# A change to a kernel

A Trainium2 kernel in raw Bass. Each change is traced through the code before it is run; then its result is given, and at the end why.

## The inputs

The reference program's inputs, by name, type and shape:

~~~text
x: float32 [6250, 256]
src: int32 [200000]
dst: int32 [200000]
edge_attr_64: float32 [200000, 64]
edge_weight: float32 [200000]
L0_gnn_weight: float32 [256, 256]
L0_gnn_attn_l: float32 [4, 64]
L0_gnn_attn_r: float32 [4, 64]
L1_gnn_ln_g: float32 [256]
L1_gnn_ln_b: float32 [256]
L1_gnn_Wq: float32 [256, 256]
L1_gnn_bq: float32 [256]
L1_gnn_Wk: float32 [256, 256]
L1_gnn_bk: float32 [256]
L1_gnn_Wv: float32 [256, 256]
L1_gnn_bv: float32 [256]
L1_gnn_Wo: float32 [256, 256]
L1_gnn_bo: float32 [256]
L1_gnn_Wdk: float32 [256, 64]
L1_gnn_bdk: float32 [256]
L1_gnn_Wdv: float32 [256, 64]
L1_gnn_bdv: float32 [256]
~~~

## The kernel

This version passes the check below. Parts that the changes do not touch are left out, as marked.

~~~python
import math
from contextlib import ExitStack
import concourse.bass as bass
from concourse import mybir
P = 128
F32 = mybir.dt.float32
F32R = mybir.dt.float32r
BF16 = mybir.dt.bfloat16
I32 = mybir.dt.int32
U32 = mybir.dt.uint32
ALU = mybir.AluOpType
ACT = mybir.ActivationFunctionType
AX = mybir.AxisListType
EPS = 1e-5
BIASED = 20
SLOPE = 0.01
CUTOFF = 5.0
H = 256
HEADS = 4
DH = H // HEADS
R = 64
LOT = 10
GROUP = 4
SPAN = P * GROUP
BLOCK_TILES = 16
BLOCK = P * BLOCK_TILES
def gnn_kernel(nc, x, x_turned, src_tiles, dst_tiles, edge_weight_tiles, src_first, dst_first, attr_groups, n_edges,
               weight, attn_l, attn_r, ln_g, ln_b, wqkv_t, bqkv, wo_t, bo, wd_t, bd, out):
    N = x.shape[0]
    BLOCKS = src_tiles.shape[1] // BLOCK_TILES
    TILES = -(-N // P)
    NP = (TILES + 1) * P
    FULL, REST = N // P, N % P
    TAB = H + 2 * HEADS
    SPARE_TILES, SPARE_ROWS = divmod(BLOCKS * BLOCK - n_edges, P)
    assert SPARE_TILES <= BLOCKS
    xt_tab = nc.dram_tensor("xt_tab", (TILES * P, TAB), F32, kind="Internal").ap()
    left_tab = nc.dram_tensor("left_tab", (TILES * P, HEADS), F32, kind="Internal").ap()
    q_tab = nc.dram_tensor("q_tab", (NP, 2 * H), F32, kind="Internal").ap()
    kv_tab = nc.dram_tensor("kv_tab", (TILES * P, 2 * H), F32, kind="Internal").ap()
    sum_tab = nc.dram_tensor("sum_tab", (NP, H), F32, kind="Internal").ap()
    with ExitStack() as top:
        def keep(name, shape, dt):
            return top.enter_context(nc.sbuf_tensor(name, shape, dt))
# ... lines 45 to 68 left out
        with nc.cleanup_on_exit(), ExitStack() as ctx:
            def sb(name, shape, dt):
                return ctx.enter_context(nc.sbuf_tensor(name, shape, dt))
            def psum(name, shape, dt):
                return ctx.enter_context(nc.psum_tensor(name, shape, dt))
            def sem(name):
                return nc.alloc_semaphore(name=name)
# ... lines 76 to 78 left out
            SLOTS = 6
# ... lines 80 to 118 left out
            PAIRS = range(0, TILES, 2)
            LOTS = LOT // 2
            stored = [sem(f"stored{j}") for j in range(LOTS)]
            projected, projected_copied = sem("projected"), sem("projected_copied")
            with nc.Block() as block:
                @block.sync
                def _(sp):
                    def load(i):
                        part = pieces[i]
                        first, end = part[0] * P, min((part[-1] + 1) * P, N)
                        sp.dma_start(x_t[:, :, first:end], x_turned[:, first:end].rearrange("(k p) n -> p k n", p=P)).then_inc(landed[i], 16)
# ... lines 130 to 156 left out
                def _(pool):
# ... lines 158 to 182 left out
                    pool.wait_ge(small_landed, 16 * 4)
                    nc.gpsimd.tensor_scalar(bo_half[:], bo_rep[:], half_one[:], no_shift[:], ALU.mult, ALU.add).then_inc(half_ready, 1)
                    pool.wait_ge(half_ready, 1)
                @block.scalar
                def _(act):
                    nc.scalar.preload_act_table(ACT.Sin)
                    def copy_projected(t):
                        act.wait_ge(projected, t + 1)
                        if t >= LOT:
                            act.wait_ge(stored[t % LOT // 2], 32 * (t // LOT))
                        nc.scalar.copy(xt_out[:, t % LOT, :], xt_ps[:, t % SLOTS, 0:TAB]).then_inc(projected_copied, 1)
                    def round_weights():
                        act.wait_ge(wd_landed, 64)
                        nc.scalar.copy(wd_hi_lo[:], wd_raw[:]).then_inc(wd_rounded, 1)
                        nc.scalar.copy(wd_bias[0:R, :], wd_raw[0:R, :]).then_inc(wd_rounded, 1)
                        nc.scalar.copy(wd_bias[R:P, :], bd_raw[R:P, :]).then_inc(wd_rounded, 1)
                    def sine():
                        act.wait_ge(angle_ready, 1)
                        nc.scalar.activation(dist[:], wrapped[:], ACT.Sin, bias=half_pi[:], scale=-math.pi / CUTOFF).then_inc(sine_ready, 1)
# ... lines 202 to 209 left out
                    def bias_products():
                        pe.wait_ge(b_ready, 1)
                        pe.wait_ge(bias_landed, 32)
                        for part, (a, b) in enumerate(((0, 512), (512, 768))):
                            for k in range(2):
                                last = nc.tensor.matmul(bias_ps[part][:, 0:b - a], b_wide[:, k, :], wqkv[:, k, a:b], start=(k == 0), stop=(k == 1))
                            last.then_inc(bias_done, 1)
# ... lines 217 to 230 left out
                def _(dve):
                    count = [0]
                    def then(ins):
                        count[0] += 1
                        ins.then_inc(dve_step, 1)
                        dve.wait_ge(dve_step, count[0])
# ... lines 237 to 265 left out
                    then(nc.vector.tensor_reduce(ends[:, 0, :], by_block, AX.X, ALU.min))
                    nc.vector.tensor_scalar(ends[:, 0, :], ends[:, 0, :], -1.0, None, ALU.mult).then_inc(ends_ready, 1)
                    dve.wait_ge(ends_ready, 2)
                    if SPARE_TILES:
# ... lines 270 to 280 left out
                    then(nc.vector.tensor_scalar(wrapped[:], wrapped[:], -CUTOFF, None, ALU.add))
                    nc.vector.scalar_tensor_tensor(out=wrapped[:], in0=wrapped[:], scalar=-1.0, in1=wrapped[:], op0=ALU.mult, op1=ALU.max).then_inc(angle_ready, 1)
                    dve.wait_ge(bias_done, 2)
                    nc.vector.scalar_tensor_tensor(out=every_row[:, 0:512], in0=bqkv_rep[:, 0:512], scalar=1.0 / H, in1=bias_ps[0][:], op0=ALU.mult, op1=ALU.add)
# ... lines 285 to 306 left out
                    then(nc.vector.tensor_scalar(dist[:], dist[:], -0.5, 0.5, ALU.mult, ALU.add))
                    nc.vector.tensor_tensor(cut[:], cut[:], dist[:], ALU.mult)
        layer0(nc, dict(
            x=x, x_sb=x_sb, ident=ident, wqkv=wqkv, bo_half=bo_half, first_idx=first_idx,
# ... lines 311 to 317 left out
class Scope:
    def __init__(self, nc, ctx, prefix):
        self.nc, self.ctx, self.prefix = nc, ctx, prefix
    def sb(self, name, shape, dt):
        return self.ctx.enter_context(self.nc.sbuf_tensor(self.prefix + name, shape, dt))
    def psum(self, name, shape, dt):
        return self.ctx.enter_context(self.nc.psum_tensor(self.prefix + name, shape, dt))
    def sem(self, name):
        return self.nc.alloc_semaphore(name=self.prefix + name)
    def sems(self, name, n):
        return [self.sem(f"{name}{j}") for j in range(n)]
def layer0(nc, shared):
# ... lines 330 to 332 left out
    C = 5
    HEAD = (2, 3, 3, 4)
    EARLY = len(HEAD)
    LATER, LAST = divmod(TILES - sum(HEAD), C)
    SIZES = HEAD + (C,) * LATER + ((LAST,) if LAST else ())
    CHUNKS = len(SIZES)
    STARTS = [sum(SIZES[:g]) for g in range(CHUNKS)]
    assert sum(SIZES) == TILES
    CHUNK_OF = [g for g in range(CHUNKS) for _ in range(SIZES[g])]
    RING = 2 * C
    DST_RING = 3 * C
    OUT = 6
    SLOTS = 3
    with nc.cleanup_on_exit(), ExitStack() as ctx:
        scope = Scope(nc, ctx, "l0_")
        sb, psum, sem, sems = scope.sb, scope.psum, scope.sem, scope.sems
        by_src = sb("by_src", [P, TILES, HEADS], F32)
        by_dst = sb("by_dst", [P, DST_RING, TAB], F32)
# ... lines 351 to 374 left out
        turned_ps = psum("turned_ps", [P, 2, 512], F32)
        q_ps = psum("q_ps", [P, SLOTS, 512], F32)
        kv_ps = psum("kv_ps", [P, SLOTS, 2 * H], F32)
        src_landed, dst_landed, x_landed = sems("src_landed", CHUNKS), sems("dst_landed", CHUNKS), sems("x_landed", CHUNKS)
        scored, leaked, topped, centred, exped, totalled, inverted, alpha_ready = (
            sem(n) for n in ("scored", "leaked", "topped", "centred", "exped", "totalled", "inverted", "alpha_ready"))
# ... lines 381 to 385 left out
        turned, turned_copied, q_done, kv_done, q_high, q_low, kv_copied = (
            sem(n) for n in ("turned", "turned_copied", "q_done", "kv_done", "q_high", "q_low", "kv_copied"))
        q_stored, kv_stored = sems("q_stored", OUT), sems("kv_stored", OUT)
        ones_ready, biased = sem("ones_ready"), sem("biased")
        def chunk(g):
            return range(STARTS[g], STARTS[g] + SIZES[g]) if 0 <= g < CHUNKS else range(0)
        def rows(t):
            return slice(t * P, (t + 1) * P)
        zeroed = sem("zeroed")
        blank = [range(a, min(a + 2, TILES + 1)) for a in range(0, TILES + 1, 2)]
        def x_loads(g):
            return len({(t + 1) * P <= x.shape[0] for t in chunk(g)})
        with nc.Block() as block:
            @block.gpsimd
            def _(pool):
# ... lines 401 to 409 left out
                for g in range(CHUNKS):
                    for i, t in enumerate(chunk(g)):
                        pool.wait_ge(normed_ready, t + 1)
                        nc.gpsimd.tensor_scalar(x_sb[:, t, :], x_sb[:, t, :], rstd[:, g, 0, i:i + 1], shift[:, g, 0, i:i + 1],
                                                ALU.mult, ALU.add).then_inc(x1_ready, 1)
                        if t >= TILES - BIASED // 2:
                            first = 2 * (t - TILES + BIASED // 2)
                            pool.wait_ge(x1_ready, first + 2)
                            for u in (first, first + 1):
                                nc.gpsimd.tensor_tensor(x_sb[:, u, :], x_sb[:, u, :], bo_half[:], ALU.add).then_inc(biased, 1)
                pool.wait_ge(x1_ready, TILES)
                pool.wait_ge(biased, BIASED)
            @block.sync
            def _(sp):
# ... lines 424 to 431 left out
                for t in range(TILES):
                    sp.wait_ge(kv_copied, t + 1)
                    sp.dma_start(kv_tab[rows(t), :], kv_out[:, t % OUT, :]).then_inc(kv_stored[t % OUT], 16)
                    sp.wait_ge(q_low, t + 1)
                    sp.dma_start(q_tab[rows(t), :], q_out[:, t % OUT, :].bitcast(F32)).then_inc(q_stored[t % OUT], 16)
                    if t + len(blank) >= TILES:
                        part = blank[t + len(blank) - TILES]
# ... lines 439 to 445 left out
            def _(pe):
                def turn_tile(t):
                    pe.wait_ge(normed_ready, t + 1)
                    if t >= 2:
                        pe.wait_ge(turned_copied, t - 1)
                    for k in range(2):
                        last = nc.tensor.transpose(turned_ps[:, t % 2, k * P:(k + 1) * P], normed[:, t % RING, k * P:(k + 1) * P], ident[:])
                    last.then_inc(turned, 1)
                for t in range(TILES):
# ... lines 455 to 462 left out
                    for k in range(2):
                        last = nc.tensor.matmul(q_ps[:, t % SLOTS, 0:H], normed_t[:, t % SLOTS, k * P:(k + 1) * P], wqkv[:, k, 0:H],
                                                start=(k == 0), stop=(k == 1))
                    last.then_inc(q_done, 1)
# ... lines 467 to 473 left out
            def _(act):
                def copy_turned(t):
                    act.wait_ge(turned, t + 1)
                    if t >= SLOTS:
                        act.wait_ge(kv_done, t - SLOTS + 1)
                    nc.scalar.activation(normed_t[:, t % SLOTS, :], turned_ps[:, t % 2, 0:H], ACT.Identity, bias=ones[:]).then_inc(turned_copied, 1)
                def round_q(t):
                    act.wait_ge(q_done, t + 1)
                    if t >= OUT:
                        act.wait_ge(q_stored[t % OUT], 16 * (t // OUT))
                    nc.scalar.copy(q_out[:, t % OUT, 0:H], q_ps[:, t % SLOTS, 0:H]).then_inc(q_high, 1)
                def copy_kv(t):
                    act.wait_ge(kv_done, t + 1)
                    if t >= OUT:
                        act.wait_ge(kv_stored[t % OUT], 16 * (t // OUT))
                    nc.scalar.copy(kv_out[:, t % OUT, :], kv_ps[:, t % SLOTS, :]).then_inc(kv_copied, 1)
                def evacuate(t):
                    if 0 <= t < TILES:
                        copy_turned(t)
                    if 0 <= t - 2 < TILES:
                        round_q(t - 2)
                        copy_kv(t - 2)
                def probabilities(g):
                    act.wait_ge(centred, g + 1)
                    if g >= 2:
                        act.wait_ge(alpha_ready, g - 1)
                    nc.scalar.activation(prob[:, g % 2, 0:SIZES[g], :], score[:, g % 2, 0:SIZES[g], :], ACT.Exp).then_inc(exped, 1)
                def root(g):
                    act.wait_ge(inverse_ready, g + 1)
                    nc.scalar.activation(rstd[:, g, :, 0:SIZES[g]], inverse[:, g, :, 0:SIZES[g]], ACT.Sqrt).then_inc(rstd_ready, 1)
                def second_norm(g, i):
                    t = STARTS[g] + i
                    if i == 0:
                        act.wait_ge(shift_ready, g + 1)
                    if t >= RING:
                        act.wait_ge(turned, t - RING + 1)
                    nc.scalar.activation(normed[:, t % RING, :], x_sb[:, t, :], ACT.Identity,
                                         bias=shift[:, g, 1, i:i + 1], scale=rstd[:, g, 1, i:i + 1]).then_inc(normed_ready, 1)
# ... lines 512 to 536 left out
            def _(dve):
                def low_q(t):
                    if 0 <= t < TILES:
                        dve.wait_ge(q_high, t + 1)
                        if t >= OUT:
                            dve.wait_ge(q_stored[t % OUT], 16 * (t // OUT))
                        nc.vector.tensor_tensor(q_out[:, t % OUT, H:2 * H], q_ps[:, t % SLOTS, 0:H], q_out[:, t % OUT, 0:H], ALU.subtract).then_inc(q_low, 1)
                def queries(tiles):
                    for t in tiles:
                        low_q(t - 3)
                def scores(g):
# ... lines 548 to 553 left out
                    while at < n:
                        t = STARTS[g] + at
                        first = t % DST_RING
                        m = min(n - at, DST_RING - first)
                        last = nc.vector.tensor_tensor(score[:, s, at:at + m, :], by_src[:, t:t + m, :], by_dst[:, first:first + m, H + HEADS:], ALU.add)
                        at += m
                    last.then_inc(scored, 1)
                    dve.wait_ge(scored, g + 1)
                    nc.vector.scalar_tensor_tensor(out=leaky[:, s, 0:n, :], in0=score[:, s, 0:n, :], scalar=SLOPE, in1=score[:, s, 0:n, :],
                                                   op0=ALU.mult, op1=ALU.max).then_inc(leaked, 1)
                def centre(g):
                    s, n = g % 2, SIZES[g]
                    dve.wait_ge(leaked, g + 1)
                    nc.vector.tensor_reduce(top_score[:, s, 0:n], leaky[:, s, 0:n, :], AX.X, ALU.max).then_inc(topped, 1)
                    dve.wait_ge(topped, g + 1)
                    nc.vector.tensor_tensor(score[:, s, 0:n, :], leaky[:, s, 0:n, :], top_score[:, s, 0:n].unsqueeze(2).broadcast_to([P, n, HEADS]),
                                            ALU.subtract).then_inc(centred, 1)
                def alphas(g):
                    s, n = g % 2, SIZES[g]
                    dve.wait_ge(exped, g + 1)
                    nc.vector.tensor_reduce(total[:, s, 0:n], prob[:, s, 0:n, :], AX.X, ALU.add).then_inc(totalled, 1)
                    dve.wait_ge(totalled, g + 1)
                    nc.vector.reciprocal(inverted_total[:, s, 0:n], total[:, s, 0:n]).then_inc(inverted, 1)
                    dve.wait_ge(inverted, g + 1)
                    nc.vector.tensor_tensor(alpha[:, s, 0:n, :], prob[:, s, 0:n, :], inverted_total[:, s, 0:n].unsqueeze(2).broadcast_to([P, n, HEADS]),
                                            ALU.mult).then_inc(alpha_ready, 1)
                def mix(g, meanwhile):
                    n = SIZES[g]
                    for i in range(n + 5):
                        if i < n:
# ... lines 584 to 586 left out
                            nc.vector.tensor_tensor(weighed[:, t % 3, :].rearrange("p (h d) -> p h d", h=HEADS),
                                                    by_dst[:, t % DST_RING, 0:H].rearrange("p (h d) -> p h d", h=HEADS),
                                                    alpha[:, g % 2, i, :].unsqueeze(2).broadcast_to([P, HEADS, DH]), ALU.mult).then_inc(weighed_ready, 1)
                        if 0 <= i - 1 < n:
                            t = STARTS[g] + i - 1
                            dve.wait_ge(weighed_ready, t + 1)
                            nc.vector.tensor_tensor(halved[:, t % 3, :], weighed[:, t % 3, 0:2 * DH], weighed[:, t % 3, 2 * DH:], ALU.add).then_inc(halved_ready, 1)
                        if 0 <= i - 2 < n:
                            t = STARTS[g] + i - 2
                            dve.wait_ge(halved_ready, t + 1)
                            nc.vector.tensor_tensor(mixed[:, t % 3, :], halved[:, t % 3, 0:DH], halved[:, t % 3, DH:], ALU.add).then_inc(mixed_ready, 1)
                        if 0 <= i - 3 < n:
                            t = STARTS[g] + i - 3
# ... lines 600 to 602 left out
                            nc.vector.tensor_tensor(x_sb[:, t, :].rearrange("p (h d) -> p h d", h=HEADS),
                                                    x_sb[:, t, :].rearrange("p (h d) -> p h d", h=HEADS),
                                                    mixed[:, t % 3, :].unsqueeze(1).broadcast_to([P, HEADS, DH]), ALU.add).then_inc(sum_ready, 1)
                        if 0 <= i - 4 < n:
                            t = STARTS[g] + i - 4
# ... lines 608 to 619 left out
                def invert(g):
                    n = SIZES[g]
                    dve.wait_ge(var_ready, g + 1)
                    nc.vector.tensor_scalar(padded_var[:, g, 0:n], mean_var[:, g, 0:n, 1], EPS, None, ALU.add).then_inc(padded, 1)
                    dve.wait_ge(padded, g + 1)
                    nc.vector.reciprocal(inverse[:, g, 0, 0:n], padded_var[:, g, 0:n]).then_inc(first_inverse, 1)
                    dve.wait_ge(first_inverse, g + 1)
                    nc.vector.tensor_tensor(unit_var[:, g, 0:n], mean_var[:, g, 0:n, 1], inverse[:, g, 0, 0:n], ALU.mult).then_inc(unit_ready, 1)
                    dve.wait_ge(unit_ready, g + 1)
                    nc.vector.tensor_scalar(padded_unit[:, g, 0:n], unit_var[:, g, 0:n], EPS, None, ALU.add).then_inc(unit_padded, 1)
                    dve.wait_ge(unit_padded, g + 1)
                    nc.vector.reciprocal(unit_inverse[:, g, 0:n], padded_unit[:, g, 0:n]).then_inc(unit_inverted, 1)
                    dve.wait_ge(unit_inverted, g + 1)
                    nc.vector.tensor_tensor(inverse[:, g, 1, 0:n], inverse[:, g, 0, 0:n], unit_inverse[:, g, 0:n], ALU.mult).then_inc(inverse_ready, 1)
                def shifts(g):
                    n = SIZES[g]
                    dve.wait_ge(rstd_ready, g + 1)
                    nc.vector.scalar_tensor_tensor(out=shift[:, g, :, 0:n], in0=mean_var[:, g, 0:n, 0].unsqueeze(1).broadcast_to([P, 2, n]), scalar=-1.0,
                                                   in1=rstd[:, g, :, 0:n], op0=ALU.mult, op1=ALU.mult).then_inc(shift_ready, 1)
                nc.vector.memset(ones[:], 1.0).then_inc(ones_ready, 1)
                late = []
                for g in range(CHUNKS + 1):
# ... lines 642 to 650 left out
                    if g < CHUNKS:
# ... lines 652 to 654 left out
                        if g < EARLY:
                            scores(g + 1)
                            centre(g + 1)
                    else:
                        queries(leaving[1:3])
                    queries(leaving[3:4])
                queries(late)
                queries(range(TILES, TILES + 3))
class Visits:
    KINDS = {"cur": (3, 1), "prev": (2, 1), "prev2": (1, 1), "now16": (16, 16), "next16": (32, 16), "now32": (32, 32), "late32": (16, 32)}
    def __init__(self, eng, name, kinds):
        self.eng, self.kinds = eng, kinds.split()
        self.cur, self.prev, self.prev2, self.now16, self.next16, self.now32, self.late32 = (
            eng.alloc_register(f"{name}_{x}") if x in self.kinds else None
            for x in ("cur", "prev", "prev2", "now16", "next16", "now32", "late32"))
        for register, kind in self.registers():
            eng.reg_mov(register, self.KINDS[kind][0])
    def registers(self):
        every = {"cur": self.cur, "prev": self.prev, "prev2": self.prev2, "now16": self.now16, "next16": self.next16,
                 "now32": self.now32, "late32": self.late32}
        return [(every[kind], kind) for kind in self.kinds]
    def of(self, c, lag):
        return self.cur if c >= lag else self.prev
    def of_last(self, c, lag):
        assert c >= lag
        return self.prev
    def before(self, c, lag):
        return self.prev if c >= lag else self.prev2
    def step(self):
        for register, kind in self.registers():
            self.eng.reg_add(register, register, self.KINDS[kind][1])
def edge_stage(nc, shared):
    ident_bf, iota, steps, src_tiles, dst_f, cut, window_f, walk, total, wd_hi_lo, wd_bias = (
        shared[n] for n in ("ident_bf", "iota", "steps", "src_tiles", "dst_f", "cut", "window_f", "walk", "total", "wd_hi_lo", "wd_bias"))
    q_tab, kv_tab, sum_tab, attr_groups, NP, N, BLOCKS = (
        shared[n] for n in ("q_tab", "kv_tab", "sum_tab", "attr_groups", "NP", "N", "BLOCKS"))
    high, low, q_win, hot, hot_t, weighed_hot = (shared[n] for n in ("high", "low", "q_win", "hot", "hot_t", "weighed_hot"))
    G = GROUP
    GROUPS = BLOCK_TILES // G
    HALF = BLOCK_TILES // 2
    with nc.cleanup_on_exit(), ExitStack() as ctx:
        scope = Scope(nc, ctx, "e_")
        sb, psum, sem, sems = scope.sb, scope.psum, scope.sem, scope.sems
        attr = sb("attr", [P, GROUPS, SPAN], F32)
        idx = sb("idx", [P, BLOCK_TILES], I32)
        kv = sb("kv", [P, BLOCK_TILES, 2 * H], F32)
        q_next = sb("q_next", [P, 2 * H], F32)
        place = sb("place", [P, BLOCK_TILES], BF16)
        gated = sb("gated", [P, BLOCK_TILES, 2 * H], F32)
        dot = sb("dot", [P, BLOCK_TILES], F32)
        silu_dot = sb("silu_dot", [P, BLOCK_TILES], F32)
        cut_now = sb("cut_now", [P, BLOCK_TILES], F32)
        attn = sb("attn", [P, BLOCK_TILES], F32)
        sums = sb("sums", [P, H], F32)
        prior = sb("prior", [P, H], F32)
        gate_ps = psum("gate_ps", [P, G, 2 * H], F32)
        q_ps = psum("q_ps", [P, G, H], F32)
        hot_ps = psum("hot_ps", [P, 2 * G, P], BF16)
        sum_ps = psum("sum_ps", [P, 2 * H], F32)
        attr_landed, idx_landed, q_landed = sems("attr_landed", GROUPS), sems("idx_landed", 2), sem("q_landed")
        q_ready, idx_free = sem("q_ready"), sems("idx_free", 2)
        kv_landed = [sems(f"kv_landed{i}_", 2) for i in range(GROUPS)]
        stored, prior_landed, all_stored = sem("stored"), sem("prior_landed"), sem("all_stored")
        high_ready, low_ready, hot_ready, turned, hot_t_ready = (
            sems(n, GROUPS) for n in ("high_ready", "low_ready", "hot_ready", "turned", "hot_t_ready"))
        gate_done, silu_ready, q_done, gated_ready, dotted, weighed_ready = (
            [sems(f"{n}{i}_", 2) for i in range(GROUPS)]
            for n in ("gate_done", "silu_ready", "q_done", "gated_ready", "dotted", "weighed_ready"))
        silu_dot_ready, attn_ready, summed = (sems(n, GROUPS) for n in ("silu_dot_ready", "attn_ready", "summed"))
        place_ready, cut_ready, sums_ready = sem("place_ready"), sem("cut_ready"), sem("sums_ready")
        go, row_ready, rest_zero, pool_ready, act_ready, dve_ready = (
            sem(n) for n in ("go", "row_ready", "rest_zero", "pool_ready", "act_ready", "dve_ready"))
        FEW = 2
        first_row = sb("first_row", [FEW, 1], I32)
        def visits(eng, t):
            return eng.value_load(walk[0:1, 0, bass.ds(t, 1)], min_val=1, max_val=-(-N // P))
        def all_visits(eng):
            return eng.value_load(total[0:1, 0:1], min_val=BLOCKS, max_val=BLOCKS * -(-N // P))
        def window_row(eng, first, r):
            return nc.s_assert_within(first + r * P, 0, NP - P,
                                      skip_runtime_bounds_check_because="a window starts at or below the largest dst")
        def slot(c, lag):
            return (c - lag) % GROUPS
        def pair(s, p):
            return slice(s * G + 2 * p, s * G + 2 * p + 2)
        def preset(eng, group, lag):
            for i, s in enumerate(group):
                eng.sem_inc(s, 2 if i + lag < GROUPS else 1)
        with nc.Block() as block:
            @block.sync
            def _(sp):
                visit = Visits(sp, "sp_e", "prev prev2 now16 next16")
                row_before, row_before2 = sp.alloc_register("sp_row_before"), sp.alloc_register("sp_row_before2")
                sp.reg_mov(row_before, 0)
                sp.reg_mov(row_before2, 0)
                def load_attr(c, t):
                    sp.wait_ge(go, 1)
                    sp.wait_ge(low_ready[c], visit.prev)
                    part = attr_groups[bass.ds(t * (GROUPS * R) + c * R, R), :]
                    sp.dma_start(attr[0:R, c, :], part).then_inc(attr_landed[c], 16)
                    sp.dma_start(attr[R:P, c, :], part).then_inc(attr_landed[c], 16)
                def load_idx(half, t):
                    sp.wait_ge(go, 1)
                    sp.wait_ge(idx_free[half], visit.prev)
                    sp.dma_start(idx[:, half * HALF:(half + 1) * HALF],
                                 src_tiles[:, bass.ds(t * BLOCK_TILES + half * HALF, HALF)]).then_inc(idx_landed[half], 16)
                def rows_of(register):
                    row = nc.s_assert_within(sp.snap(register), 0, NP - P,
                                             skip_runtime_bounds_check_because="it is a window's first row")
                    return sum_tab[bass.ds(row, P), :]
                def store_sums(taken, register):
                    sp.wait_ge(go, 1)
                    sp.wait_ge(sums_ready, taken)
                    sp.dma_start(rows_of(register), sums[:]).then_inc(stored, 16)
                def load_prior(register):
                    sp.wait_ge(go, 1)
                    sp.wait_ge(stored, visit.now16)
                    sp.dma_start(prior[:], rows_of(register)).then_inc(prior_landed, 16)
# ... lines 773 to 796 left out
            def _(pool):
# ... lines 798 to 801 left out
                FREED = 3
                AHEAD = 10
                def gather(k):
                    pool.indirect_dma_start(kv[:, k, :], None, kv_tab,
                                            bass.IndirectOffsetOnAxis(ap=idx[:, k:k + 1], axis=0)).then_inc(kv_landed[k // G][k % G // 2], 16)
                def gather_half(half):
                    pool.wait_ge(go, 1)
                    pool.wait_ge(idx_landed[half], visit.now16)
                    for k in range(half * HALF, (half + 1) * HALF):
                        if k % 2 == 0:
                            nearer = (k - AHEAD) % BLOCK_TILES
                            pool.wait_ge(go, 1)
                            pool.wait_ge(gated_ready[nearer // G][nearer % G // 2], visit.of(k, AHEAD))
                            pool.wait_ge(go, 1)
                            pool.wait_ge(gated_ready[k // G][k % G // 2], visit.prev)
                        gather(k)
                        if k == half * HALF + FREED - 1:
                            before = 1 - half
                            for s in (2 * before, 2 * before + 1):
                                for p in range(2):
                                    pool.wait_ge(kv_landed[s][p], visit.now32 if half else visit.late32)
                            pool.sem_inc(idx_free[before], 1)
                nc.gpsimd.memset(first_row[:], 0).then_inc(row_ready, 1)
# ... lines 825 to 836 left out
            def _(pe):
                visit = Visits(pe, "pe_e", "cur prev prev2")
                preset(pe, turned, 0)
                for p in range(2):
                    preset(pe, [s[p] for s in gate_done], 1)
                    preset(pe, [s[p] for s in q_done], 1)
                preset(pe, summed, 4)
                def segment_sum(c, p):
                    pe.wait_ge(weighed_ready[c][p], visit.prev)
                    if c == 0 and p == 0:
                        pe.wait_ge(sums_ready, visit.prev2)
                    for k in (2 * p, 2 * p + 1):
                        last = nc.tensor.matmul(sum_ps[:, 0:H], weighed_hot[:, c % 2, k, :], gated[:, c * G + k, H:2 * H],
                                                start=(c == 0 and k == 0), stop=(c == GROUPS - 1 and k == G - 1))
                    if p == 1:
                        last.then_inc(summed[c], 1)
                def gates(c, p):
                    s = slot(c, 1)
                    if p == 0:
                        pe.wait_ge(low_ready[s], visit.of(c, 1))
                    pe.wait_ge(gated_ready[slot(c, 2)][p], visit.of(c, 2))
                    for k in (2 * p, 2 * p + 1):
                        cols = slice(k * P, (k + 1) * P)
                        nc.tensor.matmul(gate_ps[:, k, :], high[:, s % 2, cols], wd_hi_lo[:], start=True, stop=False)
                        last = nc.tensor.matmul(gate_ps[:, k, :], low[:, s % 2, cols], wd_bias[:], start=False, stop=True)
                    last.then_inc(gate_done[s][p], 1)
                def turn_hot(c):
                    pe.wait_ge(hot_ready[c], visit.cur)
                    pe.wait_ge(hot_t_ready[slot(c, 1)], visit.of(c, 1))
                    for k in range(G):
                        last = nc.tensor.transpose(hot_ps[:, k, :], hot[:, c, :, k], ident_bf[:])
                    last.then_inc(turned[c], 1)
                def gather_q(c, p, of):
                    s = slot(c, 1)
                    if p == 0:
                        pe.wait_ge(hot_t_ready[s], of(c, 1))
                        if s == 0:
                            pe.wait_ge(q_ready, visit.cur)
                    pe.wait_ge(dotted[slot(c, 2)][p], of(c, 2))
                    for k in (2 * p, 2 * p + 1):
                        nc.tensor.matmul(q_ps[:, k, :], hot_t[:, s % 2, k, :], q_win[:, 0:H], start=True, stop=False)
                        last = nc.tensor.matmul(q_ps[:, k, :], hot_t[:, s % 2, k, :], q_win[:, H:2 * H], start=False, stop=True)
                    last.then_inc(q_done[s][p], 1)
                pe.wait_ge(dve_ready, 1)
                pe.wait_ge(act_ready, 1)
                with pe.Fori(0, all_visits(pe)):
                    for c in range(GROUPS):
                        gates(c, 0)
                        gates(c, 1)
                        segment_sum(c, 0)
                        segment_sum(c, 1)
                        turn_hot(c)
                        of = visit.of
                        if c == GROUPS - 1:
                            visit.step()
                            of = visit.of_last
                        gather_q(c, 0, of)
                        gather_q(c, 1, of)
                for c in range(GROUPS):
                    for p in range(2):
                        segment_sum(c, p)
                        if c == 0:
                            gates(c, p)
                            gather_q(c, p, visit.of)
            @block.scalar
            def _(act):
                visit = Visits(act, "act_e", "cur prev prev2 now16 now32")
                preset(act, high_ready, 0)
                preset(act, hot_t_ready, 0)
                preset(act, silu_dot_ready, 3)
                act.sem_inc(q_ready, 2)
                for p in range(2):
                    preset(act, [s[p] for s in silu_ready], 1)
                    preset(act, [s[p] for s in weighed_ready], 3)
                def silu_of_dot(c):
                    s = slot(c, 3)
                    act.wait_ge(dotted[s][1], visit.of(c, 3))
                    nc.scalar.activation(silu_dot[:, s * G:(s + 1) * G], dot[:, s * G:(s + 1) * G], ACT.Silu).then_inc(silu_dot_ready[s], 1)
                def round_attr(c):
                    act.wait_ge(attr_landed[c], visit.now32)
                    act.wait_ge(gate_done[slot(c, 2)][1], visit.of(c, 2))
                    nc.scalar.copy(high[:, c % 2, :], attr[:, c, :]).then_inc(high_ready[c], 1)
                def silu(c, p):
                    s = slot(c, 1)
                    act.wait_ge(gate_done[s][p], visit.of(c, 1))
                    nc.scalar.activation(gate_ps[:, 2 * p:2 * p + 2, :], gate_ps[:, 2 * p:2 * p + 2, :], ACT.Silu).then_inc(silu_ready[s][p], 1)
                def take_window():
                    act.wait_ge(q_landed, visit.now16)
                    act.wait_ge(q_done[GROUPS - 1][1], visit.prev)
                    nc.scalar.copy(q_win[:], q_next[:]).then_inc(q_ready, 1)
                def weigh(c):
                    s = slot(c, 3)
                    act.wait_ge(attn_ready[s], visit.of(c, 3))
                    if c == 0:
                        act.wait_ge(summed[GROUPS - 1], visit.prev2)
                    else:
                        act.wait_ge(summed[c - 1], visit.prev)
                    for k in range(G):
                        last = nc.scalar.activation(weighed_hot[:, s % 2, k, :], hot[:, s, :, k], ACT.Copy, scale=attn[:, s * G + k:s * G + k + 1])
                        if k % 2:
                            last.then_inc(weighed_ready[s][k // 2], 1)
                def copy_hot(c):
                    act.wait_ge(turned[c], visit.cur)
                    act.wait_ge(q_done[slot(c, 2)][1], visit.of(c, 2))
                    nc.scalar.copy(hot_t[:, c % 2, :, :], hot_ps[:, 0:G, :]).then_inc(hot_t_ready[c], 1)
                for k in range(0, G, 2):
                    last = nc.scalar.copy(gate_ps[:, k:k + 2, :], weighed_hot[:].rearrange("p a k n -> p a (k n)"))
                last.then_inc(act_ready, 1)
                nc.scalar.preload_act_table(ACT.Silu)
                act.wait_ge(dve_ready, 1)
                with act.Fori(0, all_visits(act)):
                    for c in range(GROUPS):
                        silu_of_dot(c)
                        if c == 1:
                            take_window()
                        round_attr(c)
                        silu(c, 0)
                        silu(c, 1)
                        weigh(c)
                        copy_hot(c)
                    visit.step()
                for c in range(GROUPS - 1):
                    silu_of_dot(c)
                    if c == 0:
                        silu(c, 0)
                        silu(c, 1)
                    weigh(c)
            @block.vector
            def _(dve):
                nc.vector.memset(kv[:, 3 * G:BLOCK_TILES, :], 0.0).then_inc(rest_zero, 1)
                visit = Visits(dve, "dve_e", "cur prev now16 now32 late32")
                preset(dve, low_ready, 0)
                preset(dve, hot_ready, 0)
                preset(dve, attn_ready, 3)
                for p in range(2):
                    preset(dve, [s[p] for s in gated_ready], 2)
                    preset(dve, [s[p] for s in dotted], 2)
                dve.sem_inc(place_ready, 2)
                dve.sem_inc(cut_ready, 2)
                nc.vector.memset(sums[:], 0.0).then_inc(sums_ready, 1)
                for t in (dot, silu_dot, attn, cut_now):
                    nc.vector.memset(t[:], 0.0)
                for t in (gated[:, 0:2 * G, H:2 * H], q_ps[:]):
                    last = nc.vector.memset(t, 0.0)
                last.then_inc(dve_ready, 1)
                def gate_rows(c, p):
                    s = slot(c, 2)
                    dve.wait_ge(kv_landed[s][p], visit.now32 if c >= 2 else visit.late32)
                    dve.wait_ge(silu_ready[s][p], visit.of(c, 2))
                    nc.vector.tensor_tensor(gated[:, pair(s, p), :], kv[:, pair(s, p), :], gate_ps[:, 2 * p:2 * p + 2, :],
                                            ALU.mult).then_inc(gated_ready[s][p], 1)
                def dot_rows(c, p):
                    s = slot(c, 2)
                    dve.wait_ge(gated_ready[s][p], visit.of(c, 2))
                    dve.wait_ge(q_done[s][p], visit.of(c, 2))
                    for k in (2 * p, 2 * p + 1):
                        rows = gated[:, s * G + k, 0:H]
                        last = nc.vector.tensor_tensor_reduce(rows, rows, q_ps[:, k, :], 1.0, 0.0,
                                                              ALU.mult, ALU.add, dot[:, s * G + k:s * G + k + 1])
                    last.then_inc(dotted[s][p], 1)
                def attend(c):
                    s = slot(c, 3)
                    cols = slice(s * G, (s + 1) * G)
                    if c == 3:
                        dve.wait_ge(cut_ready, visit.cur)
                    dve.wait_ge(silu_dot_ready[s], visit.of(c, 3))
                    nc.vector.tensor_tensor(attn[:, cols], silu_dot[:, cols], cut_now[:, cols], ALU.mult).then_inc(attn_ready[s], 1)
                def one_hot(c):
                    dve.wait_ge(weighed_ready[c][1], visit.prev)
                    if c == 0:
                        dve.wait_ge(place_ready, visit.cur)
                    nc.vector.tensor_tensor(hot[:, c, :, :], iota[:], place[:, c * G:(c + 1) * G].unsqueeze(1).broadcast_to([P, P, G]),
                                            ALU.is_equal).then_inc(hot_ready[c], 1)
                def low_attr(c):
                    dve.wait_ge(high_ready[c], visit.cur)
                    nc.vector.tensor_tensor(low[0:R, c % 2, :], attr[0:R, c, :], high[0:R, c % 2, :], ALU.subtract).then_inc(low_ready[c], 1)
                def take_sums():
                    dve.wait_ge(stored, visit.now16)
                    dve.wait_ge(go, 1)
                    dve.wait_ge(prior_landed, visit.now16)
                    dve.wait_ge(summed[GROUPS - 1], visit.prev)
                    nc.vector.tensor_tensor(sums[:], sum_ps[:, 0:H], prior[:], ALU.add).then_inc(sums_ready, 1)
                dve.wait_ge(dve_ready, 1)
                dve.wait_ge(pool_ready, 1)
                dve.wait_ge(act_ready, 1)
                gate_rows(0, 0)
                with dve.Fori(0, BLOCKS) as t:
                    n = visits(dve, t)
                    with dve.Fori(0, n) as r:
                        for c in range(GROUPS):
                            if c:
                                gate_rows(c, 0)
                            gate_rows(c, 1)
                            if c == 0:
                                dve.wait_ge(hot_ready[GROUPS - 1], visit.prev)
                                nc.vector.tensor_scalar(place[:], dst_f[:, bass.ds(t * BLOCK_TILES, BLOCK_TILES)], window_f[:, bass.ds(t, 1)],
                                                        steps[:, bass.ds(r, 1)], ALU.subtract, ALU.subtract).then_inc(place_ready, 1)
                            if c == 0:
                                dot_rows(c, 0)
                                one_hot(c)
                            else:
                                one_hot(c)
                                dot_rows(c, 0)
# ... lines 1040 to 1042 left out
                            if c == 2:
                                dve.wait_ge(attn_ready[GROUPS - 1], visit.prev)
                                nc.vector.tensor_copy(cut_now[:], cut[:, bass.ds(t * BLOCK_TILES, BLOCK_TILES)]).then_inc(cut_ready, 1)
                            if c == GROUPS - 1:
                                take_sums()
                        visit.step()
                        gate_rows(0, 0)
                for c in range(GROUPS - 1):
                    if c == 1:
                        gate_rows(c, 0)
# ... lines 1053 to 1058 left out
def output_stage(nc, shared):
    x_sb, ident, wo, bo_half, sum_tab, out, N = (
        shared[n] for n in ("x_sb", "ident", "wo", "bo_half", "sum_tab", "out", "N"))
    COUNT = -(-N // P)
    SLOTS = 3
    C = 6
    NORM_LAG = 4
    def cut_up(sizes):
        parts, at = [], 0
        while at < COUNT:
            size = min(sizes[min(len(parts), len(sizes) - 1)], COUNT - at)
            parts.append(range(at, at + size))
            at += size
        return parts
# ... lines 1073 to 1079 left out
    with nc.cleanup_on_exit(), ExitStack() as ctx:
        scope = Scope(nc, ctx, "o_")
        sb, psum, sem, sems = scope.sb, scope.psum, scope.sem, scope.sems
        sums = sb("sums", [P, COUNT, H], F32)
        sums_t = sb("sums_t", [P, SLOTS, 2 * P], F32)
# ... lines 1085 to 1091 left out
        out_ps = psum("out_ps", [P, SLOTS, 512], F32)
        landed, stored = sems("landed", len(pieces)), sem("stored")
        rest_ready = sem("rest_ready")
        turned, turned_copied, done, sum_ready, stat_ready, result_ready = (
# ... lines 1096 to 1098 left out
        def span(part):
            return slice(part[0], part[-1] + 1)
        with nc.Block() as block:
            @block.sync
            def _(sp):
                for i, part in enumerate(pieces):
                    sp.dma_start(sums[:, span(part), :],
                                 sum_tab[part[0] * P:(part[-1] + 1) * P, :].rearrange("(i p) c -> p i c", p=P)).then_inc(landed[i], 16)
                for t in range(COUNT):
                    rows = min(P, N - t * P)
                    sp.wait_ge(result_ready, t + 1)
                    sp.dma_start(out[t * P:t * P + rows, :], sums[0:rows, t, :]).then_inc(stored, 16)
                sp.wait_ge(stored, 16 * COUNT)
            @block.gpsimd
            def _(pool):
                for t in range(BIASED, COUNT):
                    pool.wait_ge(turned, t - BIASED + 1)
                    nc.gpsimd.tensor_tensor(x_sb[:, t, :], x_sb[:, t, :], bo_half[:], ALU.add).then_inc(rest_ready, 1)
            @block.tensor
            def _(pe):
                def turn_tile(t):
                    if t in (part[0] for part in pieces):
                        pe.wait_ge(landed[piece_of[t]], 16)
                    if t >= 2:
                        pe.wait_ge(turned_copied, t - 1)
                    for k in range(2):
                        last = nc.tensor.transpose(turned_ps[:, t % 2, k * P:(k + 1) * P], sums[:, t, k * P:(k + 1) * P], ident[:])
                    last.then_inc(turned, 1)
# ... lines 1127 to 1140 left out
                def copy_turned(t):
                    act.wait_ge(turned, t + 1)
                    if t >= SLOTS:
                        act.wait_ge(done, t - SLOTS + 1)
                    nc.scalar.copy(sums_t[:, t % SLOTS, :], turned_ps[:, t % 2, 0:H]).then_inc(turned_copied, 1)
                def root(g):
                    if g == 0:
                        act.wait_ge(eps_ready, 1)
                    act.wait_ge(var_ready, g + 1)
                    nc.scalar.activation(spread_of[:, span(chunks[g])], mean_var[:, span(chunks[g]), 1], ACT.Sqrt, bias=eps[:]).then_inc(root_ready, 1)
                def norm(g, t):
                    if t == chunks[g][0]:
                        act.wait_ge(shift_ready, g + 1)
                    nc.scalar.activation(sums[:, t, :], x_sb[:, t, :], ACT.Identity, bias=shift[:, t:t + 1],
                                         scale=rstd[:, t:t + 1]).then_inc(result_ready, 1)
# ... lines 1156 to 1168 left out
            def _(dve):
                def add_rest(t):
                    dve.wait_ge(done, t + 1)
                    if t >= BIASED:
                        dve.wait_ge(rest_ready, t - BIASED + 1)
                    nc.vector.scalar_tensor_tensor(out=x_sb[:, t, :], in0=x_sb[:, t, :], scalar=2.0, in1=out_ps[:, t % SLOTS, 0:H],
                                                   op0=ALU.mult, op1=ALU.add).then_inc(sum_ready, 1)
                def spread(t):
                    dve.wait_ge(sum_ready, t + 1)
                    nc.vector.bn_stats(stats[:, t, :], x_sb[:, t, :]).then_inc(stat_ready, 1)
                def gather_stats(g, t):
                    dve.wait_ge(stat_ready, t + 1)
                    last = nc.vector.bn_aggr(mean_var[:, t, :], stats[:, t, :])
                    if t == chunks[g][-1]:
                        last.then_inc(var_ready, 1)
                def shifts(g):
                    cols = span(chunks[g])
                    dve.wait_ge(root_ready, g + 1)
                    nc.vector.reciprocal(rstd[:, cols], spread_of[:, cols]).then_inc(rstd_ready, 1)
                    dve.wait_ge(rstd_ready, g + 1)
                    nc.vector.scalar_tensor_tensor(out=shift[:, cols], in0=mean_var[:, cols, 0], scalar=-1.0, in1=rstd[:, cols],
                                                   op0=ALU.mult, op1=ALU.mult).then_inc(shift_ready, 1)
                nc.vector.memset(eps[:], EPS).then_inc(eps_ready, 1)
                for g, part in enumerate(chunks):
# ... lines 1193 to 1207 left out
def kernel(x, src, dst, edge_attr_64, edge_weight, L0_gnn_weight, L0_gnn_attn_l, L0_gnn_attn_r, L1_gnn_ln_g, L1_gnn_ln_b,
# ... lines 1209 to 1222 left out
    def by_tile(values):
        return np.ascontiguousarray(np.asarray(values)[order].reshape(blocks * BLOCK_TILES, P).T)
    def by_group(values):
        return np.ascontiguousarray(np.asarray(values)[order].reshape(-1, SPAN, R).transpose(0, 2, 1).reshape(-1, SPAN))
    def first_edges(values):
        return np.ascontiguousarray(np.asarray(values)[:tiles * P].reshape(tiles, P).T)
    def columns(values):
        return np.ascontiguousarray(np.asarray(values).reshape(2, P).T)
    def beside(*weights):
        return np.ascontiguousarray(np.concatenate([np.asarray(w).T for w in weights], axis=1))
    def joined(*biases):
        return np.concatenate([np.asarray(b) for b in biases])
# ... lines 1235 to 1245 left out
    args = {n: nc.dram_tensor(f"{n}_dram", v.shape, mybir.dt.from_np(v.dtype), kind="ExternalInput").ap() for n, v in arrays.items()}
    out = nc.dram_tensor("out_dram", x.shape, F32, kind="ExternalOutput").ap()
# ... lines 1248 to 1251 left out
~~~

## The check

Each version is built for the chip and then run in the instruction-level simulator with its race detector on. The run must end, and the outputs must be finite and agree with the reference within bounds. A version can fail by a data race, a semaphore race, a deadlock, NaN or inf, wrong values, a read of memory that it has not written, or a refusal by the build. The simulator fills memory that was never written with NaN and refuses most reads of bytes that still belong to an earlier tile.

## Change 1, to the kernel above

~~~diff
--- before.py
+++ after.py
@@ -705,6 +705,7 @@
         silu_dot = sb("silu_dot", [P, BLOCK_TILES], F32)
         cut_now = sb("cut_now", [P, BLOCK_TILES], F32)
         attn = sb("attn", [P, BLOCK_TILES], F32)
+        products = sb("products", [P, 2, H], F32)
         sums = sb("sums", [P, H], F32)
         prior = sb("prior", [P, H], F32)
         gate_ps = psum("gate_ps", [P, G, 2 * H], F32)
@@ -717,6 +718,7 @@
         stored, prior_landed, all_stored = sem("stored"), sem("prior_landed"), sem("all_stored")
         high_ready, low_ready, hot_ready, turned, hot_t_ready = (
             sems(n, GROUPS) for n in ("high_ready", "low_ready", "hot_ready", "turned", "hot_t_ready"))
+        multiplied = sems("multiplied", GROUPS)
         gate_done, silu_ready, q_done, gated_ready, dotted, weighed_ready = (
             [sems(f"{n}{i}_", 2) for i in range(GROUPS)]
             for n in ("gate_done", "silu_ready", "q_done", "gated_ready", "dotted", "weighed_ready"))
@@ -872,7 +874,7 @@
                         pe.wait_ge(hot_t_ready[s], of(c, 1))
                         if s == 0:
                             pe.wait_ge(q_ready, visit.cur)
-                    pe.wait_ge(dotted[slot(c, 2)][p], of(c, 2))
+                    pe.wait_ge(multiplied[slot(c, 2)] if p else dotted[slot(c, 2)][p], of(c, 2))
                     for k in (2 * p, 2 * p + 1):
                         nc.tensor.matmul(q_ps[:, k, :], hot_t[:, s % 2, k, :], q_win[:, 0:H], start=True, stop=False)
                         last = nc.tensor.matmul(q_ps[:, k, :], hot_t[:, s % 2, k, :], q_win[:, H:2 * H], start=False, stop=True)
@@ -907,9 +909,19 @@
                 act.sem_inc(q_ready, 2)
                 for p in range(2):
                     preset(act, [s[p] for s in silu_ready], 1)
+                preset(act, [s[1] for s in dotted], 3)
+                for p in range(2):
                     preset(act, [s[p] for s in weighed_ready], 3)
+                def add_products(c):
+                    s = slot(c, 3)
+                    act.wait_ge(multiplied[s], visit.of(c, 3))
+                    for k in range(2, G):
+                        last = nc.scalar.activation(products[:, k - 2, :], gated[:, s * G + k, 0:H], ACT.Copy,
+                                                    accum_out=dot[:, s * G + k:s * G + k + 1])
+                    last.then_inc(dotted[s][1], 1)
                 def silu_of_dot(c):
                     s = slot(c, 3)
+                    act.wait_ge(dotted[s][0], visit.of(c, 3))
                     act.wait_ge(dotted[s][1], visit.of(c, 3))
                     nc.scalar.activation(silu_dot[:, s * G:(s + 1) * G], dot[:, s * G:(s + 1) * G], ACT.Silu).then_inc(silu_dot_ready[s], 1)
                 def round_attr(c):
@@ -946,16 +958,18 @@
                 act.wait_ge(dve_ready, 1)
                 with act.Fori(0, all_visits(act)):
                     for c in range(GROUPS):
-                        silu_of_dot(c)
+                        add_products(c)
                         if c == 1:
                             take_window()
                         round_attr(c)
+                        silu_of_dot(c)
                         silu(c, 0)
                         silu(c, 1)
                         weigh(c)
                         copy_hot(c)
                     visit.step()
                 for c in range(GROUPS - 1):
+                    add_products(c)
                     silu_of_dot(c)
                     if c == 0:
                         silu(c, 0)
@@ -970,13 +984,14 @@
                 preset(dve, attn_ready, 3)
                 for p in range(2):
                     preset(dve, [s[p] for s in gated_ready], 2)
-                    preset(dve, [s[p] for s in dotted], 2)
+                preset(dve, [s[0] for s in dotted], 2)
+                preset(dve, multiplied, 2)
                 dve.sem_inc(place_ready, 2)
                 dve.sem_inc(cut_ready, 2)
                 nc.vector.memset(sums[:], 0.0).then_inc(sums_ready, 1)
                 for t in (dot, silu_dot, attn, cut_now):
                     nc.vector.memset(t[:], 0.0)
-                for t in (gated[:, 0:2 * G, H:2 * H], q_ps[:]):
+                for t in (gated[:, 0:2 * G, :], q_ps[:]):
                     last = nc.vector.memset(t, 0.0)
                 last.then_inc(dve_ready, 1)
                 def gate_rows(c, p):
@@ -989,11 +1004,15 @@
                     s = slot(c, 2)
                     dve.wait_ge(gated_ready[s][p], visit.of(c, 2))
                     dve.wait_ge(q_done[s][p], visit.of(c, 2))
-                    for k in (2 * p, 2 * p + 1):
-                        rows = gated[:, s * G + k, 0:H]
-                        last = nc.vector.tensor_tensor_reduce(rows, rows, q_ps[:, k, :], 1.0, 0.0,
-                                                              ALU.mult, ALU.add, dot[:, s * G + k:s * G + k + 1])
-                    last.then_inc(dotted[s][p], 1)
+                    if p == 0:
+                        for k in range(2):
+                            rows = gated[:, s * G + k, 0:H]
+                            last = nc.vector.tensor_tensor_reduce(rows, rows, q_ps[:, k, :], 1.0, 0.0,
+                                                                  ALU.mult, ALU.add, dot[:, s * G + k:s * G + k + 1])
+                        last.then_inc(dotted[s][0], 1)
+                    else:
+                        rows = gated[:, pair(s, 1), 0:H]
+                        nc.vector.tensor_tensor(rows, rows, q_ps[:, 2:4, :], ALU.mult).then_inc(multiplied[s], 1)
                 def attend(c):
                     s = slot(c, 3)
                     cols = slice(s * G, (s + 1) * G)
~~~

### Trace

1. The hunks, in order.
- New SBUF tensor `products`, [128, 2, 256] fp32, 2 KiB per partition.
- Four new semaphores `multiplied[0..3]`.
- TensorE `gather_q` for p = 1 waits on `multiplied[slot(c, 2)]` in place of `dotted[..][1]`; this guards `q_ps[:, 2:4, :]`.
- ScalarE presets `dotted[s][1]` with lag 3. New `add_products` reads `gated[:, s*4+k, 0:H]` for k = 2, 3, writes `products[:, k-2, :]` and columns of `dot`, and increments `dotted[s][1]`. `silu_of_dot` gains a wait on `dotted[s][0]`.
- The ScalarE loop and tail call `add_products(c)`; `silu_of_dot` moves behind `round_attr`.
- VectorE presets `dotted[s][0]` and `multiplied` with lag 2; the memset of `gated` widens to all columns of tiles 0 to 7.
- `dot_rows` p = 1 becomes an in-place multiply of `gated[:, pair(s, 1), 0:H]` by `q_ps[:, 2:4, :]`, incrementing `multiplied[s]`.

2. Do the counts meet? In trip v (from 0) `cur` = 3+v, `prev` = 2+v. `preset` gives 2 where i + lag < 4, else 1, so `multiplied` starts at 2, 2, 1, 1.
- Trip 0: `dot_rows(0,1)` has s = 2 and lifts `multiplied[2]` to 2; c = 1 lifts `multiplied[3]` to 2; c = 2 and 3 lift `multiplied[0]` and `[1]` to 3.
- `add_products(0)`: s = 1, waits for `prev` = 2, met by the preset. c = 1: s = 2, needs 2, met by `dot_rows(0,1)`. c = 2: s = 3, needs 2, met by `dot_rows(1,1)`. c = 3: s = 0, needs `cur` = 3, met by `dot_rows(2,1)`.
- Trip 5, c = 0: s = 1, needs 7, which is 2 plus six increments from `dot_rows(3,1)` of trips 0 to 4 only if six ran; five ran, so the value is 2+5 = 7. The count agrees.
- `dotted[s][1]` starts at 2, 1, 1, 1. `add_products(0)` lifts `dotted[1][1]` to 2 and `silu_of_dot(0)` waits for 2; at c = 3 `dotted[0][1]` reaches 3 against `cur` = 3.
- The tail runs c = 0, 1, 2 with `prev` = 2+V and needs `multiplied[2]`, `[3]` = 1+V+1, from the VectorE tail, whose `dot_rows` calls are left out.
The printed waits are all attainable.

3. PSUM. `q_ps` is [128, 4, 256] fp32, so k = 0, 1 fill one 2 KiB bank and k = 2, 3 the next. The only VectorE read of the second bank is now the multiply, and TensorE waits on its `multiplied` with the presets and lag that `dotted[..][1]` had. For `gather_q(1,1)` in trip 0: `multiplied[3]` ≥ 2, raised by `dot_rows(1,1)`, the reader of what `gather_q(0,1)` wrote. The multiply has a single PSUM input, within the limit of one that the Trainium skill page "PSUM — Partial Sum Buffer" sets for VectorE. No bank conflict arises here.

4. First read of `gated` columns 0:H. `add_products(0)` in trip 0 passes on the preset and reads tiles 6 and 7. The widened memset covers tiles 0 to 7, and it sits before the `q_ps` memset that carries `dve_ready`, on which ScalarE waits. Tiles 10, 11 and 14, 15 are written by `gate_rows(0,1)` and `gate_rows(1,1)` and multiplied before `multiplied[2]`, `[3]` reach 2. No unwritten bytes are read.

5. Can `gate_rows` overwrite tiles that `add_products` still reads? ScalarE reads slot s at step n+3; VectorE rewrites pair p = 1 of that slot in `gate_rows` at step n+6. That call waits on `silu_ready[s'][1]` from `silu(c, 1)` at step n+5. In trip 0, `gate_rows(3,1)` writes tiles 6, 7 and waits for `silu_ready[1][1]` ≥ 3; the preset is 2 and `silu(2,1)` raises it, after `add_products(0)`. Between them ScalarE itself waited in `silu_of_dot(0)` for `dotted[1][1]` ≥ 2, the completion of the last read. That wait plus `silu_ready` closes the hazard.

6. `dot` columns. ScalarE now writes columns s*4+2, s*4+3 through `accum_out`; `silu_of_dot` reads all four after waiting on both `dotted[s][0]` and `dotted[s][1]`. The Trainium skill page "VectorE: DVE Perf Modes" warns that an accumulator output of ScalarE read by the next instruction can be stale without a semaphore; here the wait is present. The increment hangs on k = 3 only, and the PSUM page states that the ScalarE queue is strict FIFO, which covers k = 2. The rewrite four steps later follows `weigh`'s wait on `attn_ready[s]`, which in turn follows `silu_dot_ready[s]`, so the earlier read has completed.

7. `products` is rewritten at every step and never read. Are two ScalarE writes of `products[:, 1, :]` ordered? `add_products(c)` ends in `dotted[s][1]`, `silu_of_dot(c)` waits for it on ScalarE, and `add_products(c+1)` comes later in the stream. The tail has the same pairing. Within one call k = 2 and 3 write different halves. The overwrite is ordered by that wait.

8. Is there a cycle? `add_products(c)` needs the multiply of VectorE step c-1, which needs `gated_ready` and `q_done` from `gather_q` at step c-2. The old `silu_of_dot(c)` stood at the same place and waited on `dotted[s][1]` from that same VectorE call, so the dependence at the head of the step is unchanged. `silu_of_dot` now follows `round_attr(c)`, which waits on `attr_landed[c]` and `gate_done` of step c-1. `load_attr` waits on `low_ready[c]` of the previous trip, and `gates` at step c-1 waits on `low_ready` and `gated_ready` of steps before c. None needs `silu_dot_ready` of step c. At c = 1 `take_window` waits on `q_landed` and `q_done[3][1]` from `gather_q(0,1)`, which needs `multiplied[2]` ≥ `prev2`+... `of(0, 2)` = `prev`; VectorE step 0 supplies it. The order of `attend` and `low_attr` and the load of `q_next` are left out.

9. Semaphore overshoot. `multiplied[s]` has two waiters. TensorE waits at step n, and the next increment, at n+4, needs later `q_done` values from TensorE. ScalarE waits at n+1, and the next increment needs `gated_ready` behind `silu_ready` of n+3. `dotted[s][0]` is bounded the same way for ScalarE. `dotted[s][1]` is now preset, raised and awaited by ScalarE alone. Each wait is met by one definite increment.

10. Legality and values. The activation has fp32 SBUF operands and an fp32 accumulator output, which the Trainium skill page "ScalarE: Activation LUTs" allows, and it lists copy in every table set. The sum of `gated` times `q` over 256 columns equals the old `dot`. Whether the accumulator restarts at each instruction, the Trainium skill does not say. SBUF grows by 2 KiB; the total cannot be formed from the printed lines.

11. Weighing. No fault follows from the printed lines. The riskiest new access is ScalarE's read of `gated[:, s*4+k, 0:H]` against the next `gate_rows(c,1)`, closed by `dve.wait_ge(silu_ready[s][p], ...)` behind ScalarE's wait on `dotted[s][1]`. The remaining doubt is the builder's handling of `accum_out` and the space. The version should pass.

Verdict before the run: it passes the check (chance of passing: 77 in 100).

### Result

The version passed the check. It also gave the right result on a Trainium2 chip.

## Why change 1 passed

A near version read memory that it had not written, or went out of bounds:

~~~text
RuntimeError: Attempt to read data for sbuf tensor e_gated (id: 86) accessed memory that's potentially conflicting with
  - l0_kv_out (line 322, 
~~~

From that version to this one:

~~~diff
--- before.py
+++ after.py
@@ -992,5 +992,5 @@
                 for t in (dot, silu_dot, attn, cut_now):
                     nc.vector.memset(t[:], 0.0)
-                for t in (gated[:, 0:2 * G, H:2 * H], q_ps[:]):
+                for t in (gated[:, 0:2 * G, :], q_ps[:]):
                     last = nc.vector.memset(t, 0.0)
                 last.then_inc(dve_ready, 1)
~~~

The exposed place is the first trip of `add_products`. At c = 0 it has s = `slot(0, 3)` = 1 and waits for `multiplied[1]` to reach `prev` = 2. `preset(dve, multiplied, 2)` already gives 2, so ScalarE reads `gated[:, 6, 0:H]` and `gated[:, 7, 0:H]` without waiting for any `gate_rows` on slot 1, whose first write of those tiles is `gate_rows(3, 1)`.

The check refuses most reads of bytes that still belong to an earlier tile. The memset of `gated[:, 0:2 * G, :]` writes tiles 0 to 7 in all 512 columns. It stands before the `q_ps` memset that increments `dve_ready`, and `act.wait_ge(dve_ready, 1)` precedes the loop.

The near version cleared only `H:2 * H`. Its message names `e_gated` against `l0_kv_out`, a tensor of the earlier stage. It names no instruction; the reader is likely this activation.

The narrow memset sufficed in the original kernel: the early reader of these tiles was `segment_sum`, on columns `H:2 * H`, and `dot_rows` read `0:H` only behind `gated_ready`, preset 2 for slots 0 and 1, which hold these tiles, against a wait for 3. No chip run of the near version is shown.

The trace in hindsight. Step 4 decided it: it found the read of tiles 6 and 7 on the preset and the widened memset behind `dve_ready`.

Step 2 says "which is 2 plus six increments"; 7 is 2 plus five, as the same line then corrects. Step 8 first writes "≥ `prev2`" for `gather_q(0,1)`; the wait is `prev`, also corrected in place.

The tail count in step 2 and the cycle check in step 8 rested partly on left-out lines, as stated there; the run ended, so both hold. The result also settles the added SBUF space and that `accum_out` yields the right `dot`, on the chip too.

To carry over. When a change adds a reader to a software pipeline whose semaphores are preset, work out which tiles and columns its first trip reads on the preset alone, and check that the set-up memset covers all of those bytes and is waited for.
